# A change to a kernel

A Trainium2 kernel in raw Bass for eight cores. Each change is traced through the code before it is run; then its result is given, and at the end why.

## The inputs

From the reference program:

~~~python
kernel_name = 'mk_decoder_preln_d1_seqx_r4_006ba0'
~~~

The reference program's inputs, by name, type and shape, before any split over the cores:

~~~text
x: float32 [32, 128, 512]
ctx_512: float32 [32, 128, 128]
L0_attn_W_in: float32 [512, 1536]
L0_attn_b_in: float32 [1536]
L0_attn_W_out: float32 [512, 512]
L0_attn_b_out: float32 [512]
L0_attn_gamma: float32 [512]
L0_attn_beta: float32 [512]
L0_ffn_W_r: float32 [8, 512]
L0_ffn_b_r: float32 [8]
L0_ffn_W1: float32 [2048, 512]
L0_ffn_b1: float32 [2048]
L0_ffn_W2: float32 [512, 2048]
L0_ffn_b2: float32 [512]
L0_ffn_A1: float32 [8, 8, 512]
L0_ffn_B1: float32 [8, 2048, 8]
L0_ffn_A2: float32 [8, 8, 2048]
L0_ffn_B2: float32 [8, 512, 8]
~~~

## The kernel

This version passes the check below. Parts that the changes do not touch are left out, as marked.

~~~python
from contextlib import ExitStack
import numpy as np
import concourse.bass as bass
from concourse import mybir
F32 = mybir.dt.float32
F16 = mybir.dt.float16
ALU = mybir.AluOpType
ACT = mybir.ActivationFunctionType
AX = mybir.AxisListType
NCORES = 8
P = 128
BATCH, S, D = 32, 128, 512
ROWS = BATCH // NCORES
GB = 2
NG = ROWS // GB
T = GB * S
KC = D // P
F = 2048
FC = F // P
NH, KVH, DH = 32, 8, 16
HPG = NH // KVH
PAIRS = NH // 2
SLOT = 64
NE, R = 8, 8
ER = NE * R
# ... lines 26 to 33 left out
SW = 2.0 ** 10
# ... lines 35 to 38 left out
RING = 8
# ... lines 40 to 42 left out
    def __init__(self, sem, per_group, by=1):
        self.sem, self.per_group, self.by = sem, per_group, by
    def count(self, g, k=None):
        k = self.per_group if k is None else k
        return g * (self.per_group * self.by) + k * self.by
class Chain:
    def __init__(self, eng, sig):
        self.eng, self.sig, self.g, self.n = eng, sig, 0, 0
# ... lines 51 to 55 left out
    def link(self, instruction):
        self.step(instruction)
        self.eng.wait_ge(self.sig.sem, self.sig.count(self.g, self.n))
    def end(self):
        assert self.n == self.sig.per_group, (self.sig.sem, self.n)
def build(nc, x_d, keys_d, ctx_d, kconst_d, w_in_d, cols_d, b_kv_d, w_out_d, b_out_d,
          a1r_d, b_r_d, w1t_d, w2t_d, b2_d, b1t_d, a2t_d, b2t_d, rope_d, kd_d, out_d):
    ctx = ExitStack()
    with ctx:
        def sb(name, shape, dt=F32):
            return ctx.enter_context(nc.sbuf_tensor(name, shape, dt))
        def sem(name):
            return ctx.enter_context(nc.semaphore(name))
        def sig(name, per_group, by=1):
            return Signal(sem(name), per_group, by)
# ... lines 71 to 77 left out
        a2 = sb("a2", [P, FC, 2, ER], F16)
        lb1h = sb("lb1h", [P, F], F16)
        lb1l = sb("lb1l", [P, F], F16)
        lb2h = sb("lb2h", [P, D], F16)
        lb2l = sb("lb2l", [P, D], F16)
# ... lines 83 to 90 left out
        cos, sin = rope[:, 0, :], rope[:, 1, :]
        idf = sb("idf", [P, P])
        idb = sb("idb", [P, P], F16)
# ... lines 94 to 99 left out
        def part_b(i, n=1):
            return region_b[:, i:i + n, :].rearrange("p a n -> p (a n)")
        X = sb("X", [P, NG, GB, D])
# ... lines 103 to 117 left out
        ffn_scratch = sb("ffn_scratch", [P, 1536])
        rot = [[t.rearrange("p (i h n) -> p i h n", i=2, h=2) for t in (part_b(7), r1)] for r1 in (ffn_scratch[:, 0:1024], part_b(4))]
        EX = sb("EX", [P, 2, HPG * P])
        prs = [t.bitcast(F16).rearrange("p (b h n) -> p b h n", b=GB, h=2)
               for t in (EX[:, :, :].rearrange("p b n -> p (b n)"), part_b(5))]
# ... lines 123 to 127 left out
        QA0 = sb("QA0", [P, GB, KC, S])
        QA = [QA0, part_b(6).rearrange("p (b k t) -> p b k t", b=GB, k=KC)]
        qas0 = sb("qas0", [P, 2, KC, T], F16)
        qas = [qas0, halves(part_b(1))]
# ... lines 132 to 138 stand in the diff
        QxT = [[pairs(KV0[:, 0, :, :].rearrange("p h n -> p (h n)")), pairs(t)]
               for t in (ffn_scratch[:, 0:1024], part_b(6))]
        ex = [EX[:, 0, :], EX[:, 1, :], *(Q2[:, i, :] for i in range(2)),
              KV0[:, 1, 0, :], ffn_scratch[:, 1024:1536], *(part_b(4)[:, i * D:(i + 1) * D] for i in range(2))]
        OT = [qas0[:, i].rearrange("p k t -> p (k t)").bitcast(F32) for i in range(2)]
        keys = part_b(6)[:, 0:ROWS * S].rearrange("p (r t) -> p r t", r=ROWS)
        khl = part_b(6)[:, ROWS * S:].bitcast(F16).rearrange("p (a r t) -> p a r t", a=2, r=ROWS)
        kx = sb("kx", [P, GB, KVH, 2, P], F16)
        vst = KV0[:, 1, 0, 0:GB * P].rearrange("p (b n) -> p b n", b=GB)
        vf = sb("vf", [P, GB, KVH, 2 * DH])
        Qx0 = sb("Qx0", [P, NH, SLOT], F16)
        Qx = [Qx0[:, :, :], XN[:, :, :].rearrange("p b n -> p (b n)").bitcast(F16).rearrange("p (h e) -> p h e", h=NH)]
# ... lines 151 to 156 left out
        lg = sb("lg", [P, GB, NE])
        top = sb("top", [P, 5, GB])
        sel = sb("sel", [P, 8, GB, NE])
# ... lines 160 to 163 left out
        both = sb("both", [P, GB])
        routing = sb("routing", [P, 6 * GB * P // 2])
        zf = routing[:, 0:2 * GB * ER].rearrange("p (b k e) -> p b k e", b=GB, k=2)
        zz = routing[:, 2 * GB * ER:4 * GB * ER].bitcast(F16).rearrange("p (b k h e) -> p b k h e", b=GB, k=2, h=2)
        drho = routing[:, 4 * GB * ER:4 * GB * ER + GB * P].rearrange("p (b n) -> p b n", b=GB)
# ... lines 169 to 179 stand in the diff
        stages += [(i, 2 * D, D) for i in range(KC)]
        stages += [(0, 0, KC * U1W), (0, KC * U1W, D), (0, KC * U1W + D, FC * ER)]
        stages += [(i, 0, 2048) for i in range(KC)]
        banks = [ctx.enter_context(nc.psum_tensor(f"bank{i}", [P, 512], F32)) for i in range(8)]
# ... lines 184 to 190 stand in the diff
        A_B = [AB[3], UB]
        O_B = [AB[0], UB]
        Y_B = [[AB[4], AB[3]], [FB[0], FB[1]]]
# ... lines 194 to 225 left out
        rot_done = [sig(f"kv_of_row{b}_rotated", 1) for b in range(GB)]
# ... lines 227 to 283 left out
        pool_x = sig("pool_step_x", 2 * GB)
        f1_ps = sig("hidden1_in_psum", FC)
        h1_rdy = sig("hidden1_ready", FC)
# ... lines 287 to 307 stand in the diff
        pieces = []
        for k in range(KC):
            pieces.append(([((0, P), w_in_v[:, k, D:])], (2 * D,), w_in[:, 0, k, D:], w_in[:, 1, k, D:], SW))
        for k in range(KC):
            pieces.append(([((0, P), w_in_v[:, k, 0:D])], (D,), w_in[:, 0, k, 0:D], w_in[:, 1, k, 0:D], SW))
        pieces.append(([((0, P), w_out_d.rearrange("(k p) n -> p k n", p=P))], (KC, D), w_out[:, 0], w_out[:, 1], SW))
        pieces.append(([((0, P), a1r_d.rearrange("(k p) n -> p k n", p=P))], (KC, U1W), a1r[:, :, 0, :], a1r[:, :, 1, :], SW))
        pieces.append(([((0, ER), b2t_d), ((ER, P), b2t_d)], (D,), lb2h[:, :], lb2l[:, :], LORA_SCALE * SW))
        pieces.append(([((0, P), a2t_d.rearrange("(c p) n -> p c n", p=P))], (FC, ER), a2[:, :, 0, :], a2[:, :, 1, :], SW))
        pieces.append(([((0, ER), b1t_d), ((ER, P), b1t_d)], (F,), lb1h[:, :], lb1l[:, :], LORA_SCALE * SW))
        for k in range(KC):
            pieces.append(([((0, P), w1_v[:, k, :])], (F,), w1[:, 0, k, :], w1[:, 1, k, :], SW))
# ... lines 320 to 326 left out
        def staged(i, rows=P):
            shape = pieces[i][1]
            place, first, _ = stages[slot_of[i]]
# ... lines 330 to 333 left out
        def split_before(i):
            place, first, n = stages[slot_of[i]]
# ... lines 336 to 345 left out
        def _(sp):
            def load_piece(i):
                if i >= BEFORE_W2:
                    sp.wait_ge(x1_rdy.sem, x1_rdy.count(NG - 1))
                if split_before(i):
                    wait_split(sp, split_before(i))
                for (r0, r1), src in pieces[i][0]:
                    sp.dma_start(staged(i)[r0:r1], src).then_inc(s_stage[slot_of[i]], 16)
            def spread_keys(g):
                for a in range(2):
                    for i, part in enumerate((0, 0, 1)):
                        at = a * SLOT + i * DH
                        sp.dma_start(kx[at:at + DH, :, :, a, :],
                                     kd_d[part, g * GB:(g + 1) * GB].rearrange("b (g d) t -> d b g t", d=DH)).then_inc(kx_in.sem, 16)
            def store_max(g, b):
                sp.wait_ge(mT_rdy.sem, mT_rdy.count(g, b + 1))
                for a in range(2):
                    for i in range(2):
                        at = a * SLOT + 3 * DH + i
                        sp.dma_start(QxT[g][b][at:at + 1, :, :], mT[a * PAIRS:(a + 1) * PAIRS, b, i, :]).then_inc(mT_in[b].sem, 16)
            sp.dma_start(cols[:, :], cols_d).then_inc(s_cols, 16)
            sp.dma_start(X[:, 0, :, :], x_d[0:GB].rearrange("b s d -> s b d")).then_inc(x_in[0], 16)
            for i in range(KC):
                load_piece(i)
            sp.dma_start(X[:, 1, :, :], x_d[GB:2 * GB].rearrange("b s d -> s b d")).then_inc(x_in[1], 16)
            sp.dma_start(bkv[:, :], b_kv_d.partition_broadcast(P)).then_inc(s_bkv, 16)
            for i in range(KC, W_OUT):
                load_piece(i)
            sp.dma_start(rope[:, :, :], rope_d).then_inc(s_rope, 16)
            load_piece(W_OUT)
            sp.dma_start(keys[:, :, :], keys_d.rearrange("b n t -> n b t")).then_inc(s_kc, 16)
            sp.dma_start(bout[:, :], b_out_d.partition_broadcast(P)).then_inc(s_rows, 16)
            sp.dma_start(b2b[:, :], b2_d.partition_broadcast(P)).then_inc(s_rows, 16)
            sp.dma_start(brb[:, :], b_r_d.partition_broadcast(P)).then_inc(s_rows, 16)
            for i in range(W_OUT + 1, W_OUT + 6):
                load_piece(i)
            sp.wait_ge(s_khi, 1)
            sp.wait_ge(s_klo, 1)
            sp.dma_start(kd_d.rearrange("a b n t -> n a b t"), khl[:, :, :, :]).then_inc(s_kd, 16)
            sp.wait_ge(s_const, N_CONST)
            for a in range(2):
                at = a * SLOT + 3 * DH
                sp.dma_start(kx[at:at + DH, :, :, a, :], kconst_d).then_inc(s_kconst, 16)
            sp.wait_ge(s_kd, 16)
            spread_keys(0)
            sp.wait_ge(pr_hi.sem, pr_hi.count(0))
            sp.wait_ge(pr_lo.sem, pr_lo.count(0))
            sp.dma_start(vst, ctx_d[0:GB].rearrange("b t n -> t b n")).then_inc(v_in.sem, 16)
            load_piece(W_OUT + 6)
            store_max(0, 0)
# ... lines 396 to 401 stand in the diff
            sp.dma_start(vst, ctx_d[GB:2 * GB].rearrange("b t n -> t b n")).then_inc(v_in.sem, 16)
            for i in range(BEFORE_W2, n_pieces):
                load_piece(i)
            for b in range(GB):
                store_max(1, b)
            for g in range(NG):
                for b in range(GB):
                    sp.wait_ge(out_rdy.sem, out_rdy.count(g, b + 1))
                    sp.dma_start(out_d[g * GB + b], OUT[:, b, :]).then_inc(out_st.sem, 16)
            sp.wait_ge(out_st.sem, out_st.count(NG - 1))
        @block.gpsimd
        def _(pool):
            for i, v in enumerate((EPS, -0.5, -1.0, SA)):
                pool.memset(small[:, i, :], v).then_inc(s_pconst, 1)
            pool.memset(idf[:, :], 0.0).then_inc(s_pconst, 1)
            pool.memset(idb[:, :], 0.0).then_inc(s_pconst, 1)
# ... lines 418 to 435 left out
            def norm_scales(g):
# ... lines 437 to 447 left out
                pool.tensor_tensor(n[:, 6, :], n[:, 0, :], ones[:, 0:GB], ALU.add).then_inc(base1.sem, 1)
                n1.end()
            def add_bout(g, b):
                pool.wait_ge(base_rdy.sem, base_rdy.count(g, b + 1))
                pool.tensor_tensor(X[:, g, b, :], X[:, g, b, :], bout[:, :], ALU.add).then_inc(bo_added.sem, 1)
# ... lines 453 to 462 left out
            def rotate_sum(g, b):
# ... lines 464 to 466 left out
                pool.tensor_tensor(kv, by_cos, by_sin, ALU.add).then_inc(rot_done[b].sem, 1)
                pool.wait_ge(rot_done[b].sem, rot_done[b].count(g))
                pool.tensor_tensor(KV[g][:, b, 0, :], KV[g][:, b, 0, :], KV[g][:, b, 1, :], ALU.mult).then_inc(pr_rdy[b].sem, 1)
            def token_weights(g, b):
                w = wn[:, g, b:b + 1]
                pool.wait_ge(norms.sem, norms.count(g, 2 * (b + 1)))
                l1.link(pool.tensor_tensor(w, ss[:, g, b, 0:1], ss[:, g, b, 1:2], ALU.mult))
                l1.link(pool.tensor_tensor(w, w, small[:, 1, 0:1], ALU.pow))
                pool.tensor_tensor(w, w, small[:, 3, 0:1], ALU.mult).then_inc(wn_rdy.sem, 1)
            def query_norm(g, b):
                pool.wait_ge(stats2.sem, stats2.count(g, b + 1))
                rsqrt(xc, nrm[:, g, 8, b:b + 1], mv[:, g, 1, b, 1:2], nrm[:, g, 7, b:b + 1]).then_inc(norm2.sem, 1)
# ... lines 479 to 490 stand in the diff
            pool.wait_ge(s_rope, 16)
            l1.begin(0)
# ... lines 493 to 519 left out
            ffn_norm(0, 0)
            ffn_norm(0, 1)
            xc.end()
# ... lines 523 to 535 stand in the diff
            act.activation(ones16[:, :], ones[:, 0:1], ACT.Copy).then_inc(s_ones16, 1)
            def scale_weights(i):
                act.wait_ge(s_stage[slot_of[i]], stage_count(i))
                act.activation(staged(i), staged(i), ACT.Copy, scale=pieces[i][4]).then_inc(s_scaled, 1)
            def high_weights(i):
# ... lines 541 to 544 left out
                act.activation(pieces[i][2], staged(i), ACT.Copy, scale=1.0 if i in POOL_PIECES else pieces[i][4]).then_inc(s_hi, 1)
            def scale_xn(g, b):
                act.wait_ge(xnT_ps.sem, xnT_ps.count(g, b + 1))
                for k in range(KC):
                    cs = slice(k * P, (k + 1) * P)
                    last = act.activation(xn1[g][:, b, cs], TURN_B[g][b][:, cs], ACT.Identity, scale=gamma[:, k:k + 1], bias=beta[:, k:k + 1])
                last.then_inc(xg_rdy.sem, 1)
            def make_base(g):
                act.wait_ge(base1.sem, base1.count(g))
                act.wait_ge(pool_n1.sem, pool_n1.count(g))
                for b in range(GB):
                    act.wait_ge(xn_rdy.sem, xn_rdy.count(g, b + 1))
                    act.activation(X[:, g, b, :], X[:, g, b, :], ACT.Identity, scale=nrm[:, g, 6, b:b + 1], bias=nrm[:, g, 5, b:b + 1]).then_inc(base_rdy.sem, 1)
            def high_xn(g, b):
                act.wait_ge(xg_rdy.sem, xg_rdy.count(g, b + 1))
                act.activation(xnT[g][:, 0, :, b * S:(b + 1) * S], xn1[g][:, b, :].rearrange("p (k t) -> p k t", k=KC), ACT.Copy, scale=SX).then_inc(xn_hi.sem, 1)
# ... lines 561 to 565 left out
            def high_product(g, b):
                act.wait_ge(pr_rdy[b].sem, pr_rdy[b].count(g))
                act.wait_ge(wn_rdy.sem, wn_rdy.count(g, b + 1))
                act.activation(prs[g][:, b, 0, :], KV[g][:, b, 0, :], ACT.Copy, scale=wn[:, g, b:b + 1]).then_inc(pr_hi.sem, 1)
            def scale_q(g, b):
                act.wait_ge(a_rdy.sem, a_rdy.count(g, b + 1))
                act.wait_ge(q_ps.sem, q_ps.count(g))
                for c in range(KC):
                    src = Q_B[g][c // 2][:, (c % 2) * T + b * S:(c % 2) * T + (b + 1) * S]
                    act.activation(QA[g][:, b, c, :], src, ACT.Identity,
                                   scale=acol[:, g, b, c:c + 1], bias=bqa[:, g, b, c:c + 1]).then_inc(qa_rdy.sem, 1)
            def high_keys():
                act.wait_ge(s_kc, 16)
                act.activation(khl[:, 0], keys[:, :, :], ACT.Copy, scale=SQ).then_inc(s_khi, 1)
            def high_values(g, b):
# ... lines 581 to 583 left out
                act.activation(vf[:, b, :, 0:DH], vst[:, b, :].rearrange("p (g e) -> p g e", g=KVH), ACT.Copy).then_inc(v_rdy.sem, 1)
            def high_query(g, b):
# ... lines 586 to 589 left out
                act.activation(Qx[b].rearrange("p h (s e) -> p h s e", e=DH)[:, :, 0:3:2, :],
                               Q2[:, b, :].rearrange("p (h e) -> p h e", h=NH).unsqueeze(2).to_broadcast([P, NH, 2, DH]), ACT.Copy, scale=SQ).then_inc(qx_hi.sem, 1)
            def second_queries(g, b):
                act.wait_ge(qxT_ps.sem, qxT_ps.count(g, 2 * b + 2))
                src = AB[2][:, :].bitcast(F16).rearrange("p (q t) -> p q t", t=P)
                act.activation(QxT[g][b][:, PAIRS // 2:, :], src, ACT.Copy).then_inc(qxT_b.sem, 1)
            def exps(g, b, u):
# ... lines 597 to 604 left out
                act.activation(ex[n % RING], AB[1 + u % 2][:, :], ACT.Exp, scale=SCORE_SCALE / (SQ * SQ), bias=lnsa[:, :]).then_inc(ex_rdy.sem, 1)
            def copy_values(g, b, h):
# ... lines 607 to 609 left out
                act.activation(OT[h], AB[3 + h][:, :], ACT.Copy).then_inc(ot_rdy.sem, 1)
            def high_h3(g, b):
                act.wait_ge(h3T_ps.sem, h3T_ps.count(g, b + 1))
                act.activation(h3T[:, 0, :, b * S:(b + 1) * S], AB[b][:, :].rearrange("p (k t) -> p k t", k=KC), ACT.Copy, scale=SX).then_inc(h3_hi.sem, 1)
            def router_exps(g):
                act.wait_ge(top_rdy.sem, top_rdy.count(g))
                for b in range(GB):
                    act.activation(sel[:, 7, b, :], lg[:, b, :], ACT.Exp, bias=top[:, 1, b:b + 1], accum_out=sume[:, b:b + 1]).then_inc(rho_rdy.sem, 1)
                    act.activation(rho[:, b:b + 1], top[:, 2, b:b + 1], ACT.Exp, bias=top[:, 1, b:b + 1]).then_inc(rho_rdy.sem, 1)
            def gelu(g, c, out, product, done, read):
                act.wait_ge(product.sem, product.count(g, c + 1))
                if c >= 2:
# ... lines 622 to 631 stand in the diff
            high_weights(1)
            act.wait_ge(s_cols, 16)
            scale_xn(0, 0)
# ... lines 635 to 725 left out
        def _(dve):
# ... lines 727 to 732 left out
            for e in range(NE):
                dve.memset(descend[:, e:e + 1], float(NE - e)).then_inc(s_const, 1)
            dve.wait_ge(s_cols, 16)
            dve.wait_ge(s_const, N_CONST)
            l1, xc, ff, turned = Chain(dve, dve_l1), Chain(dve, dve_x), Chain(dve, dve_ff), Chain(dve, dve_rot)
            def low_weights(i, part=0, parts=1):
                loads, shape, hi, lo, scale = pieces[i]
# ... lines 740 to 745 left out
            def low_keys():
                dve.wait_ge(s_khi, 1)
                dve.scalar_tensor_tensor(khl[:, 1], keys[:, :, :], SQ, khl[:, 0], ALU.mult, ALU.subtract).then_inc(s_klo, 1)
# ... lines 749 to 756 left out
            def norm_x(g):
                dve.wait_ge(norm1.sem, norm1.count(g))
                for b in range(GB):
                    dve.tensor_scalar(xn1[g][:, b, :], X[:, g, b, :], mv[:, g, 0, b, 0:1], nrm[:, g, 4, b:b + 1], ALU.subtract, ALU.mult).then_inc(xn_rdy.sem, 1)
            def low_xn(g, b):
                dve.wait_ge(xn_hi.sem, xn_hi.count(g, b + 1))
                bs = slice(b * S, (b + 1) * S)
                dve.scalar_tensor_tensor(xnT[g][:, 1, :, bs], xn1[g][:, b, :].rearrange("p (k t) -> p k t", k=KC), SX, xnT[g][:, 0, :, bs], ALU.mult, ALU.subtract).then_inc(xn_lo.sem, 1)
            def bias_kv(g, b):
                dve.wait_ge(s_bkv, 16)
                dve.wait_ge(kv_ps.sem, kv_ps.count(g, b + 1))
                for h in range(2):
                    dve.scalar_tensor_tensor(KV[g][:, b, h, :], KV_B[g][b][h][:, :], 1.0 / (SX * SW), bkv[:, h * D:(h + 1) * D], ALU.mult, ALU.add).then_inc(kv_rdy.sem, 1)
            def rotate(g, b):
# ... lines 771 to 781 left out
                dve.tensor_tensor(kv, by_cos, by_sin, ALU.add).then_inc(rot_done[b].sem, 1)
                dve.wait_ge(rot_done[b].sem, rot_done[b].count(g))
                dve.tensor_tensor(KV[g][:, b, 0, :], KV[g][:, b, 0, :], KV[g][:, b, 1, :], ALU.mult).then_inc(pr_rdy[b].sem, 1)
            def low_product(g, b):
                dve.wait_ge(pr_hi.sem, pr_hi.count(g, b + 1))
                dve.scalar_tensor_tensor(prs[g][:, b, 1, :], KV[g][:, b, 0, :], wn[:, g, b:b + 1], prs[g][:, b, 0, :], ALU.mult, ALU.subtract).then_inc(pr_lo.sem, 1)
# ... lines 788 to 793 left out
            def split_qa(g, b):
                bs = slice(b * S, (b + 1) * S)
                dve.wait_ge(qa_rdy.sem, qa_rdy.count(g, KC * (b + 1)))
                dve.tensor_copy(qas[g][:, 0, :, bs], QA[g][:, b]).then_inc(qa_hi.sem, 1)
                dve.wait_ge(qa_hi.sem, qa_hi.count(g, b + 1))
                dve.tensor_tensor(qas[g][:, 1, :, bs], QA[g][:, b], qas[g][:, 0, :, bs], ALU.subtract).then_inc(qa_lo.sem, 1)
            def make_x1(g, b):
                dve.wait_ge(y_ps.sem, y_ps.count(g, b + 1))
                dve.wait_ge(bo_added.sem, bo_added.count(g, b + 1))
                dve.scalar_tensor_tensor(X[:, g, b, :], Y_B[g][b][:, :], 1.0 / (SQ * SW), X[:, g, b, :], ALU.mult, ALU.add).then_inc(x1_rdy.sem, 1)
# ... lines 804 to 806 left out
            def make_query(g, b):
                dve.wait_ge(norm2.sem, norm2.count(g, b + 1))
                dve.tensor_scalar(Q2[:, b, :], X[:, g, b, :], mv[:, g, 1, b, 0:1], nrm[:, g, 8, b:b + 1], ALU.subtract, ALU.mult).then_inc(q2_rdy.sem, 1)
            def low_query(g, b):
# ... lines 811 to 816 left out
                dve.scalar_tensor_tensor(Qx[b][:, :, DH:2 * DH], Q2[:, b, :].rearrange("p (h e) -> p h e", h=NH), SQ, Qx[b][:, :, 0:DH], ALU.mult, ALU.subtract).then_inc(qx_lo.sem, 1)
            def first_queries(g, b):
                dve.wait_ge(qxT_ps.sem, qxT_ps.count(g, 2 * b + 1))
                src = AB[1][:, :].bitcast(F16).rearrange("p (q t) -> p q t", t=P)
                dve.tensor_copy(QxT[g][b][:, 0:PAIRS // 2, :], src).then_inc(qxT_a.sem, 1)
            def take_max(g, b, u):
                dve.wait_ge(sc_ps.sem, sc_ps.count(g, KVH * b + u + 1))
                dve.tensor_reduce(negm[:, b, :, 2 * u:2 * u + 2].rearrange("p a q -> p q a"), AB[3 + u % 2][:, :].rearrange("p (q a t) -> p q a t", q=2, a=2),
                                  AX.X, ALU.max, negate=True).then_inc(max_done.sem, 1)
            def split_max(g, b):
# ... lines 827 to 829 left out
                dve.scalar_tensor_tensor(mT[:, b, 1, :], rows, 1.0 / SM, mT[:, b, 0, :], ALU.mult, ALU.subtract).then_inc(mT_rdy.sem, 1)
            def divide_values(g, b, h):
# ... lines 832 to 835 left out
                dve.tensor_tensor(ON[:, h, :].rearrange("t (p g e) -> t p g e", p=HPG, g=HPG), acc[:, :, :, 0:DH],
                                  sums.to_broadcast([P, HPG, HPG, DH]), ALU.mult).then_inc(on_rdy.sem, 1)
            def add_attention(g, b, h):
                dve.wait_ge(on_rdy.sem, on_rdy.count(g, 2 * b + h + 1))
                half = slice(h * D // 2, (h + 1) * D // 2)
                dve.tensor_tensor(X[:, g, b, half], X[:, g, b, half], ON[:, h, :], ALU.add).then_inc(x2_rdy.sem, 1)
# ... lines 842 to 844 left out
            def make_h3(g, b):
                dve.wait_ge(norm3.sem, norm3.count(g, b + 1))
                dve.tensor_scalar(XN[:, b, :], X[:, g, b, :], mv[:, g, 2, b, 0:1], nrm[:, g, 9, b:b + 1], ALU.subtract, ALU.mult).then_inc(h3_rdy.sem, 1)
            def low_h3(g, b):
                dve.wait_ge(h3_hi.sem, h3_hi.count(g, b + 1))
                bs = slice(b * S, (b + 1) * S)
                dve.scalar_tensor_tensor(h3T[:, 1, :, bs], AB[b][:, :].rearrange("p (k t) -> p k t", k=KC), SX, h3T[:, 0, :, bs], ALU.mult, ALU.subtract).then_inc(h3_lo.sem, 1)
# ... lines 852 to 861 left out
            def rank(g):
# ... lines 863 to 865 left out
                first_of(lg[:, :, :], top[:, 0, :], sel[:, 2])
                xc.link(dve.scalar_tensor_tensor(sel[:, 3], sel[:, 2], -HUGE, lg[:, :, :], ALU.mult, ALU.add))
                dve.tensor_reduce(top[:, 2, :].unsqueeze(2), sel[:, 3], AX.X, ALU.max).then_inc(top_rdy.sem, 1)
            def route(g):
                dve.wait_ge(top_rdy.sem, top_rdy.count(g))
                first_of(sel[:, 3], top[:, 2, :], sel[:, 4])
                u1 = rt[:, :, 0:ER].rearrange("p b (e r) -> p b e r", r=R)
                def masked(k, m):
                    return dve.tensor_tensor(zf[:, :, k, :].rearrange("p b (e r) -> p b e r", r=R), u1,
                                             sel[:, m].unsqueeze(3).to_broadcast([P, GB, NE, R]), ALU.mult)
                xc.step(masked(0, 2))
                xc.link(dve.tensor_tensor(sel[:, 5], sel[:, 4], sel[:, 2], ALU.subtract))
                xc.link(masked(1, 5))
# ... lines 879 to 884 stand in the diff
            def finish_routing(g):
                dve.wait_ge(zT_ps.sem, zT_ps.count(g))
                dve.tensor_copy(zT[:, :, :], AB[0][:, 0:T].bitcast(F16).rearrange("p (k t) -> p k t", k=2)).then_inc(zT_rdy.sem, 1)
# ... lines 888 to 893 stand in the diff
                ff.link(dve.reciprocal(w1st[:, :], sume[:, :]))
                ff.link(dve.tensor_tensor(both[:, :], rho1[:, :], w1st[:, :], ALU.mult))
                ff.link(dve.tensor_scalar(w1st[:, :], w1st[:, :], 1.0 / (SH * SW), None, ALU.mult))
            def weigh_hidden(g, c):
# ... lines 898 to 905 stand in the diff
                if c >= 2:
                    dve.wait_ge(hs_lo.sem, hs_lo.count(g, c - 1))
                dve.scalar_tensor_tensor(HS[:, s, :], H1[:, s, :], SH, T2[:, s, :], ALU.mult, ALU.add).then_inc(hs_rdy.sem, 1)
            def low_sum(g, c):
                dve.wait_ge(hs_hi.sem, hs_hi.count(g, c + 1))
# ... lines 911 to 931 stand in the diff
                dve.wait_ge(yf_ps.sem, yf_ps.count(g, b + 1))
                dve.wait_ge(b2_added.sem, b2_added.count(g, b + 1))
                dve.scalar_tensor_tensor(OUT[:, b, :], bank[:, :], w1st[:, b:b + 1], X[:, g, b, :], ALU.mult, ALU.add).then_inc(out_rdy.sem, 1)
# ... lines 935 to 1048 left out
            for c in range(FC + 2):
# ... lines 1050 to 1052 left out
                    first_queries(1, c // 2 - 1)
                if c in (10, 14):
                    split_max(1, c // 4 - 2)
# ... lines 1056 to 1061 stand in the diff
                    weigh_hidden(0, c - 1)
                if c in W2_LOW:
                    i, half = divmod(W2_LOW.index(c), 2)
                    low_weights(BEFORE_W2 + i, half, 2)
                if c == FC + 1:
                    for b in range(GB):
                        add_b2(0, b)
# ... lines 1069 to 1076 stand in the diff
                    end_row(1, 0, 1)
                    stats_x2(1, 0)
                if n == 13:
# ... lines 1080 to 1093 left out
            xc.end()
            ff.end()
            finish_routing(1)
# ... lines 1097 to 1102 stand in the diff
                    weigh_hidden(1, c - 1)
# ... lines 1104 to 1110 stand in the diff
        @block.tensor
        def _(pe):
            AHEAD = 3
            LAG = 4
            PASSES = ((0, 0), (0, 1), (1, 0))
            mm = pe.matmul
            def keep_warm(bank, count):
                for _ in range(count):
                    mm(bank[:, 0:P], idb[:, :], idb[:, :], start=True, stop=True)
            def turn(src, b, bank, src_count, done):
                pe.wait_ge(*src_count)
                for k in range(KC):
                    last = pe.transpose(bank[:, k * P:(k + 1) * P], src[:, b, k * P:(k + 1) * P], idf[:, :])
                last.then_inc(done.sem, 1)
# ... lines 1125 to 1134 left out
            def project_kv(g, b, half):
# ... lines 1136 to 1142 left out
                bs = slice(b * S, (b + 1) * S)
                for k in range(2 * half, 2 * half + 2):
                    if g == 0:
                        wait_split(pe, k + 1)
                    for xp in range(2):
                        for h in range(2):
                            for wp in range(2 - xp):
                                last = mm(out[h][:, :], xnT[g][:, xp, k, bs], w_in[:, wp, k, (1 + h) * D:(2 + h) * D],
                                          start=(k == 0 and xp == 0 and wp == 0), stop=(k == KC - 1 and xp == 1),
                                          skip_group_check=True)
                if half == 1:
                    last.then_inc(kv_ps.sem, 1)
            def project_q(g, c):
# ... lines 1156 to 1160 left out
                for k in range(KC):
                    for xp, wp in PASSES:
                        last = mm(Q_B[g][c // 2][:, (c % 2) * T:(c % 2 + 1) * T], w_in[:, wp, k, c * P:(c + 1) * P], xnT[g][:, xp, k, :],
                                  start=(k == 0 and (xp, wp) == PASSES[0]), stop=(k == KC - 1 and (xp, wp) == PASSES[-1]))
                if c % 2 == 1:
                    last.then_inc(q_ps.sem, 1)
            def sum_tokens(g, b):
# ... lines 1168 to 1173 left out
                for c in range(KC):
                    col = b * KC + c
                    for part in range(2):
                        last = mm(A_B[g][:, col:col + 1], prs[g][:, b, part, c * P:(c + 1) * P], ones16[:, :], start=(part == 0), stop=(part == 1))
                last.then_inc(a_ps.sem, 1)
            def project_y(g, b, chunks):
# ... lines 1180 to 1188 left out
                for c in chunks:
                    for xp, wp in PASSES:
                        last = mm(Y_B[g][b][:, :], qas[g][:, xp, c, b * S:(b + 1) * S], w_out[:, wp, c, :],
                                  start=(c == 0 and (xp, wp) == PASSES[0]), stop=(c == KC - 1 and (xp, wp) == PASSES[-1]))
                if chunks[-1] == KC - 1:
                    last.then_inc(y_ps.sem, 1)
            def turn_queries(g, b):
# ... lines 1196 to 1204 left out
                for q in range(PAIRS):
                    dst = AB[1 + q // 8][:, :].bitcast(F16)[:, (q % 8) * P:(q % 8 + 1) * P]
                    last = pe.transpose(dst, Qx[b][:, 2 * q:2 * q + 2, :].rearrange("p h e -> p (h e)"), idb[:, :])
                    if q % 8 == 7:
                        last.then_inc(qxT_ps.sem, 1)
# ... lines 1210 to 1214 left out
            def scores_for_max(g, b, u):
                n = KVH * b + u
                bank = AB[3 + u % 2]
# ... lines 1218 to 1229 left out
                for q in range(2):
                    last = mm(bank[:, q * 2 * P:(q + 1) * 2 * P], QxT[g][b][:, 2 * u + q, :],
                              kx[:, b, u, :, :].rearrange("p h t -> p (h t)"), start=True, stop=True)
                last.then_inc(sc_ps.sem, 1)
            def shifted_scores(g, b, u):
# ... lines 1235 to 1241 left out
                for a in range(2):
                    last = mm(AB[1 + u % 2][:, a * 2 * P:(a + 1) * 2 * P], kx[:, b, u, a, :],
                              QxT[g][b][:, 2 * u:2 * u + 2, :].rearrange("p q t -> p (q t)"), start=True, stop=True)
                last.then_inc(st_ps.sem, 1)
            def weigh_values(g, b, h):
# ... lines 1247 to 1253 left out
                for i in range(HPG):
                    last = mm(AB[3 + h][i * 2 * DH:(i + 1) * 2 * DH, :], vf[:, b, HPG * h + i, :], ex[(n + i) % RING], start=True, stop=True, skip_group_check=True)
                last.then_inc(pv_done.sem, 1)
            def turn_values(g, b, h):
# ... lines 1258 to 1260 left out
                elif g == 0:
                    if b:
                        pe.wait_ge(a_rdy.sem, a_rdy.count(1))
# ... lines 1264 to 1270 stand in the diff
                    for q in range(2):
                        at, src = (2 * q + a) * P, (2 * a + q) * P
                        last = pe.transpose(O_B[b][:, at:at + P], OT[h][:, src:src + P], idf[:, :])
                last.then_inc(o_ps.sem, 1)
            def adapter_and_router(g, b):
                pe.wait_ge(h3_lo.sem, h3_lo.count(g, b + 1))
                at = b * 2 * U1W
                bs = slice(b * S, (b + 1) * S)
                for k in range(KC):
                    mm(AB[0][:, at:at + 2 * U1W], h3T[:, 0, k, bs], a1r[:, k, :, :].rearrange("p h w -> p (h w)"),
                       start=(k == 0), stop=False, skip_group_check=True)
                    last = mm(AB[0][:, at:at + U1W], h3T[:, 1, k, bs], a1r[:, k, 0, :], start=False, stop=(k == KC - 1), skip_group_check=True)
                last.then_inc(u1_ps.sem, 1)
            def turn_routing(g):
                pe.wait_ge(zz_rdy.sem, zz_rdy.count(g))
                for k in range(2):
                    for b in range(GB):
                        dst = AB[0][:, 0:T].bitcast(F16)[:, (k * GB + b) * S:(k * GB + b + 1) * S]
                        last = pe.transpose(dst, zz[:, b, k].rearrange("p h e -> p (h e)"), idb[:, :])
                last.then_inc(zT_ps.sem, 1)
                pe.wait_ge(drho_rdy.sem, drho_rdy.count(g))
# ... lines 1292 to 1297 stand in the diff
                    if g == 0:
                        wait_split(pe, BEFORE_W2)
                        pe.wait_ge(x1_rdy.sem, x1_rdy.count(1))
# ... lines 1301 to 1304 left out
                cs = slice(c * P, (c + 1) * P)
                for k in range(KC):
                    for xp, wp in PASSES:
                        mm(HB[g][c][:, 0:T], w1[:, wp, k, cs], h3T[:, xp, k, :], start=(k == 0 and (xp, wp) == PASSES[0]), stop=False,
                           skip_group_check=True)
            def adapter_in(g, c, k):
                cs = slice(c * P, (c + 1) * P)
                mm(HB[g][c][:, 0:T], lb1h[:, cs], zT[:, k, :], start=False, stop=False, skip_group_check=True)
                return mm(HB[g][c][:, 0:T], lb1l[:, cs], zT[:, k, :], start=False, stop=True, skip_group_check=True)
# ... lines 1314 to 1316 left out
                    pe.wait_ge(rhoB_rdy.sem, rhoB_rdy.count(g))
                adapter_in(g, c, 0).then_inc(f1_ps.sem, 1)
# ... lines 1319 to 1340 stand in the diff
                for xp, wp in PASSES:
                    mm(bank[:, :], hs[:, xp, c, b * S:(b + 1) * S], w2[:, wp, c, :], start=(c == 0 and (xp, wp) == PASSES[0]), stop=False,
                       skip_group_check=True)
# ... lines 1344 to 1351 left out
                width_chunk(b, FB[b], c)
            def width_out_last(g, c):
                pe.wait_ge(hs_hi.sem, hs_hi.count(g, c + 1))
# ... lines 1355 to 1370 stand in the diff
            turn_xn(0, 0)
            turn_xn(0, 1)
            keep_warm(AB[0], WARM_UP[1])
# ... lines 1374 to 1424 left out
            turn_h3(0, 1)
            adapter_and_router(0, 1)
            for c in range(AHEAD):
# ... lines 1428 to 1433 stand in the diff
                for _ in range(count):
                    b, c = w2_steps.pop(0)
                    width_out(0, b, c)
                    if c == FC - 1:
                        adapter_up(0, b, FB[b])
            for c in range(FC + 2):
                at = divmod(2 * (c - 4), KVH)
                if AHEAD + 3 <= c < FC:
                    hidden(0, c)
                if 4 <= c < 12:
                    scores_for_max(1, *at)
# ... lines 1445 to 1458 left out
                if 4 <= c < 12:
                    scores_for_max(1, at[0], at[1] + 1)
                if c in (2, 4):
# ... lines 1462 to 1469 stand in the diff
            w2_next(W2_BESIDE[0])
            for n in range(GB * KVH + LAG):
# ... lines 1472 to 1475 left out
                if n in TURN_AT:
                    turn_values(1, *divmod(TURN_AT.index(n), 2))
# ... lines 1478 to 1485 stand in the diff
            adapter_and_router(1, 0)
            w2_next(W2_BESIDE[2])
            turn_h3(1, 1)
            w2_next(W2_BESIDE[3])
            adapter_and_router(1, 1)
            w2_next(len(w2_steps))
# ... lines 1492 to 1497 stand in the diff
                if c == 0:
                    first_hidden(1, 0)
# ... lines 1500 to 1513 left out
            second_down(1, FC - 1)
            for c in range(FC - 2, FC):
# ... lines 1516 to 1526 stand in the diff
WEIGH_AT = (5, 9, 13, 16)
EVAC_AT = (6, 10, 14)
# ... lines 1529 to 1575 left out
~~~

## The check

Each version is built for the chip and then run in the instruction-level simulator with its race detector on. The run must end, and the outputs must be finite and agree with the reference within bounds. A version can fail by a data race, a semaphore race, a deadlock, NaN or inf, wrong values, a read of memory that it has not written, or a refusal by the build. The simulator fills memory that was never written with NaN and refuses most reads of bytes that still belong to an earlier tile.

## Change 1, to the kernel above

~~~diff
--- before.py
+++ after.py
@@ -132,7 +132,6 @@
         Q2 = QA0[:, :, :, :].rearrange("p b k t -> p b (k t)")
         ON = KV0[:, 1, 1, :].rearrange("p (h n) -> p h n", h=2)
         T2 = ffn_scratch[:, 0:512].rearrange("p (s t) -> p s t", s=2)
-        t2s = ffn_scratch[:, 512:1024].bitcast(F16).rearrange("p (s a t) -> p s a t", s=2, a=2)
         HS = ffn_scratch[:, 1024:1536].rearrange("p (s t) -> p s t", s=2)
         def pairs(flat):
             return flat.bitcast(F16).rearrange("p (q t) -> p q t", t=P)
@@ -169,11 +168,12 @@
         zT = sb("zT", [P, 2, T], F16)
         rhoB = sb("rhoB", [P, T])
         hs = sb("hs", [P, 2, FC, T], F16)
-        u2, us, z2f, z2g = (T2[:, i // 2, (i % 2) * GB * ER:(i % 2 + 1) * GB * ER].rearrange("p (b e) -> p b e", b=GB)
-                            for i in range(4))
-        z2s = sin[:, 0:GB * ER].bitcast(F16).rearrange("p (b h e) -> p b h e", b=GB, h=2)
-        z2T = cos[:, 0:GB * P // 2].bitcast(F16).rearrange("p (b t) -> p b t", b=GB)
+        z2f = T2[:, 0, :]
+        z2T = cos.bitcast(F16).rearrange("p (a t) -> p a t", a=2)
+        maskT = sin[:, 0:T // 2].bitcast(F16)
+        masks = sin[:, T // 2:].bitcast(F16).rearrange("p (b k e) -> p b k e", b=GB, k=2)
         hs_flat = hs[:, :, :, :].rearrange("p a c t -> p (a c t)").bitcast(F32)
+        a2f = part_b(7).rearrange("p (c e) -> p c e", c=FC)
         places = [hs_flat[:, 0:2048], hs_flat[:, 2048:4096], part_b(0, 2), part_b(2, 2), part_b(4, 2)]
         stages = [(i, 0, 2048) for i in range(5)]
         stages[:KC] = [(i, 0, 2 * D) for i in range(KC)]
@@ -184,7 +184,7 @@
         FB, UB, AB = banks[0:2], banks[2], banks[3:8]
         YL = AB[0:2]
         HB = [[FB[0], AB[3], AB[4], FB[1]] + [(third, FB[0], FB[1])[(c - 4) % 3] for c in range(4, FC)] for third in (AB[0], AB[2])]
-        UBv = UB[:, :].rearrange("p (b h e) -> p b h e", b=4, h=2)
+        MASK_B = UB[:, T:].bitcast(F16)[:, 0:T]
         TURN_B = [[FB[0], FB[1]], [FB[0], FB[1]]]
         KV_B = [[[AB[3], AB[4]], [UB, AB[0]]], [[FB[0], FB[1]], [UB, AB[0]]]]
         Q_B = [[AB[1], AB[2]], [FB[0], FB[1]]]
@@ -287,21 +287,21 @@
         f2_ps = sig("hidden2_in_psum", FC)
         h2_rdy = sig("hidden2_ready", FC)
         t2_rdy = sig("weighted2_ready", FC)
-        t2_hi = sig("weighted2_high", FC)
-        t2_lo = sig("weighted2_low", FC)
         hs_rdy = sig("hidden_sum_ready", FC)
         hs_hi = sig("hidden_sum_high", FC)
         hs_lo = sig("hidden_sum_low", FC)
+        s_a2f = sem("adapter_down_in_fp32_loaded")
         u2_used = sig("u2_product_done", FC)
         us_ps = sig("u2_and_us_in_psum", 1)
         z2_rdy = sig("z2_parts_ready", 1)
-        z2T_ps = sig("z2T_in_psum", 1)
-        z2T_rdy = sig("z2T_ready", 1)
+        mk_rdy = sig("expert_masks_ready", 2)
+        mk_ps = sig("expert_masks_in_psum", 1)
+        mkT_rdy = sig("expert_masks_turned", 1)
         yf_ps = sig("ffn_out_in_psum", GB)
         b2_added = sig("b2_added", GB)
         out_rdy = sig("out_ready", GB)
         out_st = sig("out_stored", GB, 16)
-        dve_ff = sig("vector_step_ffn", 9)
+        dve_ff = sig("vector_step_ffn", 6)
         w_in_v = w_in_d.rearrange("(k p) n -> p k n", p=P)
         w1_v = w1t_d.rearrange("(k p) n -> p k n", p=P)
         w2_v = w2t_d.rearrange("(c p) n -> p c n", p=P)
@@ -396,6 +396,8 @@
             load_piece(W_OUT + 7)
             store_max(0, 1)
             load_piece(W_OUT + 8)
+            sp.wait_ge(rot_done[0].sem, rot_done[0].count(1))
+            sp.dma_start(a2f, a2t_d.rearrange("(c p) n -> p c n", p=P)).then_inc(s_a2f, 16)
             sp.wait_ge(st_ps.sem, st_ps.count(0))
             spread_keys(1)
             sp.wait_ge(pv_done.sem, pv_done.count(0))
@@ -479,12 +481,6 @@
             def ffn_norm(g, b):
                 pool.wait_ge(stats3.sem, stats3.count(g, b + 1))
                 rsqrt(xc, nrm[:, g, 9, b:b + 1], mv[:, g, 2, b, 1:2], nrm[:, g, 10, b:b + 1]).then_inc(norm3.sem, 1)
-            def low_weighted(g, c):
-                pool.wait_ge(t2_hi.sem, t2_hi.count(g, c + 1))
-                if c >= 2:
-                    pool.wait_ge(u2_used.sem, u2_used.count(g, c - 1))
-                s = c % 2
-                pool.tensor_tensor(t2s[:, s, 1, :], T2[:, s, :], t2s[:, s, 0, :], ALU.subtract).then_inc(t2_lo.sem, 1)
             pool.wait_ge(s_const, N_CONST)
             norm_scales(0)
             norm_scales(1)
@@ -523,13 +519,9 @@
             xc.begin(1)
             for b in range(GB):
                 query_norm(1, b)
-            for c in range(FC):
-                low_weighted(0, c)
             ffn_norm(1, 0)
             ffn_norm(1, 1)
             xc.end()
-            for c in range(FC):
-                low_weighted(1, c)
         @block.scalar
         def _(act):
             act.wait_ge(s_const, 1)
@@ -622,10 +614,6 @@
                     act.wait_ge(read.sem, read.count(g, c - 1))
                 act.activation(out[:, c % 2, :], HB[g][c][:, 0:T], ACT.Gelu_apprx_tanh, bias=b1c[:, c:c + 1], scale=1.0 / (SX * SW)).then_inc(done.sem, 1)
             def high_hidden(g, c):
-                act.wait_ge(t2_rdy.sem, t2_rdy.count(g, c + 1))
-                if c >= 2:
-                    act.wait_ge(u2_used.sem, u2_used.count(g, c - 1))
-                act.activation(t2s[:, c % 2, 0, :], T2[:, c % 2, :], ACT.Copy).then_inc(t2_hi.sem, 1)
                 act.wait_ge(hs_rdy.sem, hs_rdy.count(g, c + 1))
                 act.activation(hs[:, 0, c, :], HS[:, c % 2, :], ACT.Copy).then_inc(hs_hi.sem, 1)
             high_weights(0)
@@ -879,6 +867,9 @@
                 xc.link(dve.tensor_scalar(zz[:, :, :, 0, :], zf[:, :, :, :], 1.0 / SW, None, ALU.mult))
                 dve.scalar_tensor_tensor(zz[:, :, :, 1, :].rearrange("p b k e -> p (b k) e"), zf[:, :, :, :].rearrange("p b k e -> p (b k) e"), 1.0 / SW,
                                          zz[:, :, :, 0, :].rearrange("p b k e -> p (b k) e"), ALU.mult, ALU.subtract).then_inc(zz_rdy.sem, 1)
+                for k, (m, scale) in enumerate(((5, 1.0), (2, 1.0 / SW))):
+                    dve.tensor_scalar(masks[:, :, k, :].rearrange("p b (e r) -> p b e r", r=R), sel[:, m].unsqueeze(3).to_broadcast([P, GB, NE, R]),
+                                      scale, None, ALU.mult).then_inc(mk_rdy.sem, 1)
                 dve.wait_ge(rho_rdy.sem, rho_rdy.count(g))
                 for b in range(GB):
                     dve.tensor_scalar(drho[:, b, :], idf[:, :], rho[:, b:b + 1], None, ALU.mult).then_inc(drho_rdy.sem, 1)
@@ -888,6 +879,9 @@
                 dve.wait_ge(rho_ps.sem, rho_ps.count(g))
                 dve.tensor_scalar(rhoB[:, :], AB[1][:, 0:T], SH, None, ALU.mult).then_inc(rhoB_rdy.sem, 1)
                 dve.wait_ge(rhoB_rdy.sem, rhoB_rdy.count(g))
+            def keep_masks(g):
+                dve.wait_ge(mk_ps.sem, mk_ps.count(g))
+                dve.tensor_copy(maskT, MASK_B).then_inc(mkT_rdy.sem, 1)
             def expert_weights(g):
                 ff.begin(g)
                 ff.step(dve.tensor_scalar(rho1[:, :], rho[:, :], 1.0, None, ALU.add))
@@ -898,8 +892,7 @@
                 s = c % 2
                 dve.wait_ge(h2_rdy.sem, h2_rdy.count(g, c + 1))
                 if c >= 2:
-                    dve.wait_ge(t2_hi.sem, t2_hi.count(g, c - 1))
-                    dve.wait_ge(t2_lo.sem, t2_lo.count(g, c - 1))
+                    dve.wait_ge(u2_used.sem, u2_used.count(g, c - 1))
                 dve.tensor_tensor(T2[:, s, :], H2[:, s, :], rhoB[:, :], ALU.mult).then_inc(t2_rdy.sem, 1)
                 dve.wait_ge(t2_rdy.sem, t2_rdy.count(g, c + 1))
                 dve.wait_ge(h1_rdy.sem, h1_rdy.count(g, c + 1))
@@ -911,21 +904,11 @@
                 dve.tensor_tensor(hs[:, 1, c, :], HS[:, c % 2, :], hs[:, 0, c, :], ALU.subtract).then_inc(hs_lo.sem, 1)
             def adapter_out(g):
                 dve.wait_ge(us_ps.sem, us_ps.count(g))
-                dve.wait_ge(t2_lo.sem, t2_lo.count(g))
-                dve.wait_ge(hs_rdy.sem, hs_rdy.count(g))
-                ff.link(dve.tensor_reduce(T2[:, 0, :].rearrange("p (b e) -> p b e", e=ER).unsqueeze(3),
-                                          UBv.rearrange("p b h e -> p b e h"), AX.X, ALU.add))
-                def masked(dst, src, m):
-                    return dve.tensor_tensor(dst.rearrange("p b (e r) -> p b e r", r=R), src.rearrange("p b (e r) -> p b e r", r=R),
-                                             sel[:, m].unsqueeze(3).to_broadcast([P, GB, NE, R]), ALU.mult)
-                ff.link(masked(z2f[:, :, :], us[:, :, :], 2))
-                ff.link(masked(z2g[:, :, :], u2[:, :, :], 5))
-                ff.link(dve.tensor_tensor(z2f[:, :, :], z2f[:, :, :], z2g[:, :, :], ALU.add))
-                ff.link(dve.tensor_scalar(z2s[:, :, 0, :], z2f[:, :, :], 1.0 / SW, None, ALU.mult))
-                dve.scalar_tensor_tensor(z2s[:, :, 1, :], z2f[:, :, :], 1.0 / SW, z2s[:, :, 0, :], ALU.mult, ALU.subtract).then_inc(z2_rdy.sem, 1)
-            def keep_z2(g):
-                dve.wait_ge(z2T_ps.sem, z2T_ps.count(g))
-                dve.tensor_copy(z2T[:, :, :], UB[:, 0:GB * S // 2].bitcast(F16).rearrange("p (b t) -> p b t", b=GB)).then_inc(z2T_rdy.sem, 1)
+                dve.wait_ge(u2_used.sem, u2_used.count(g))
+                dve.wait_ge(mkT_rdy.sem, mkT_rdy.count(g))
+                ff.link(dve.tensor_tensor(z2f, UB[:, 0:T], maskT, ALU.mult))
+                ff.link(dve.tensor_copy(z2T[:, 0, :], z2f))
+                dve.tensor_tensor(z2T[:, 1, :], z2f, z2T[:, 0, :], ALU.subtract).then_inc(z2_rdy.sem, 1)
             def add_b2(g, b):
                 dve.scalar_tensor_tensor(X[:, g, b, :], b2b[:, :], both[:, b:b + 1], X[:, g, b, :], ALU.mult, ALU.add).then_inc(b2_added.sem, 1)
             def output(g, b, bank):
@@ -1056,6 +1039,8 @@
                 if 4 <= c < 12:
                     for u in (2 * (c % 4), 2 * (c % 4) + 1):
                         take_max(1, c // 4 - 1, u)
+                if c == 2:
+                    keep_masks(0)
                 if c >= 2:
                     low_sum(0, c - 2)
                 if 1 <= c <= FC:
@@ -1069,8 +1054,6 @@
             for n in range(GB * KVH):
                 if n == 4:
                     adapter_out(0)
-                if n == 8:
-                    keep_z2(0)
                 if n == 7:
                     end_row(1, 0, 0)
                 if n == 11:
@@ -1097,6 +1080,8 @@
             dve.wait_ge(out_st.sem, out_st.count(0))
             expert_weights(1)
             for c in range(FC + 2):
+                if c == 2:
+                    keep_masks(1)
                 if c >= 2:
                     low_sum(1, c - 2)
                 if 1 <= c <= FC:
@@ -1104,7 +1089,6 @@
                 if c in (4, 6):
                     add_b2(1, (c - 4) // 2)
             adapter_out(1)
-            keep_z2(1)
             for b in range(GB):
                 output(1, b, YL[b])
             ff.end()
@@ -1264,7 +1248,7 @@
                     else:
                         pe.wait_ge(kv_rdy.sem, kv_rdy.count(1))
                 elif b:
-                    pe.wait_ge(z2T_rdy.sem, z2T_rdy.count(0))
+                    pe.wait_ge(z2_rdy.sem, z2_rdy.count(0))
                 else:
                     pe.wait_ge(h2_rdy.sem, h2_rdy.count(0))
                 for a in range(2):
@@ -1292,6 +1276,11 @@
                 for b in range(GB):
                     last = mm(AB[1][:, b * S:(b + 1) * S], ones[:, :], drho[:, b, :], start=True, stop=True)
                 last.then_inc(rho_ps.sem, 1)
+            def turn_masks(g):
+                pe.wait_ge(mk_rdy.sem, mk_rdy.count(g))
+                for b in range(GB):
+                    last = pe.transpose(MASK_B[:, b * S:(b + 1) * S], masks[:, b].rearrange("p k e -> p (k e)"), idb[:, :])
+                last.then_inc(mk_ps.sem, 1)
             def hidden(g, c):
                 if c == 0:
                     pe.wait_ge(h3_lo.sem, h3_lo.count(g))
@@ -1319,22 +1308,18 @@
             def second_hidden(g, c):
                 pe.wait_ge(h1_rdy.sem, h1_rdy.count(g, c + 1))
                 adapter_in(g, c, 1).then_inc(f2_ps.sem, 1)
-            def down(c, at, hi, lo, first):
-                mm(UB[:, at:at + 2 * ER], hi, a2[:, c, :, :].rearrange("p h e -> p (h e)"), start=first, stop=False, skip_group_check=True)
-                return mm(UB[:, at:at + ER], lo, a2[:, c, 0, :], start=False, stop=(c == FC - 1), skip_group_check=True)
             def second_down(g, c):
-                pe.wait_ge(t2_lo.sem, t2_lo.count(g, c + 1))
-                pe.wait_ge(t2_hi.sem, t2_hi.count(g, c + 1))
-                for b in range(GB):
-                    bs = slice(b * S, (b + 1) * S)
-                    last = down(c, b * 2 * ER, t2s[:, c % 2, 0, bs], t2s[:, c % 2, 1, bs], c == 0 and b == 0)
-                last.then_inc(u2_used.sem, 1)
+                pe.wait_ge(t2_rdy.sem, t2_rdy.count(g, c + 1))
+                if c == 0:
+                    pe.wait_ge(s_a2f, 16)
+                    pe.wait_ge(mkT_rdy.sem, mkT_rdy.count(g))
+                mm(UB[0:ER, 0:T], a2f[:, c, :], T2[:, c % 2, :], start=(c == 0), stop=(c == FC - 1), skip_group_check=True).then_inc(u2_used.sem, 1)
             def sum_down(g, c):
                 pe.wait_ge(hs_lo.sem, hs_lo.count(g, c + 1))
                 pe.wait_ge(hs_hi.sem, hs_hi.count(g, c + 1))
-                for b in range(GB):
-                    bs = slice(b * S, (b + 1) * S)
-                    last = down(c, (2 + b) * 2 * ER, hs[:, 0, c, bs], hs[:, 1, c, bs], False)
+                for xp, wp in PASSES:
+                    last = mm(UB[ER:P, 0:T], a2[:, c, wp, :], hs[:, xp, c, :], start=(c == 0 and (xp, wp) == PASSES[0]),
+                              stop=(c == FC - 1 and (xp, wp) == PASSES[-1]), skip_group_check=True)
                 if c == FC - 1:
                     last.then_inc(us_ps.sem, 1)
             def width_chunk(b, bank, c):
@@ -1355,16 +1340,12 @@
                 pe.wait_ge(hs_lo.sem, hs_lo.count(g, c + 1))
                 for b in range(GB):
                     width_chunk(b, YL[b], c)
-            def turn_z2(g):
+            def adapter_up(g, b, bank):
                 pe.wait_ge(z2_rdy.sem, z2_rdy.count(g))
-                for b in range(GB):
-                    dst = UB[:, 0:GB * S // 2].bitcast(F16)[:, b * S:(b + 1) * S]
-                    last = pe.transpose(dst, z2s[:, b].rearrange("p h e -> p (h e)"), idb[:, :])
-                last.then_inc(z2T_ps.sem, 1)
-            def adapter_up(g, b, bank):
-                pe.wait_ge(z2T_rdy.sem, z2T_rdy.count(g))
-                mm(bank[:, :], z2T[:, b, :], lb2h[:, :], start=False, stop=False, skip_group_check=True)
-                mm(bank[:, :], z2T[:, b, :], lb2l[:, :], start=False, stop=True, skip_group_check=True).then_inc(yf_ps.sem, 1)
+                bs = slice(b * S, (b + 1) * S)
+                for xp, wp in PASSES:
+                    last = mm(bank[:, :], z2T[:, xp, bs], (lb2h, lb2l)[wp][:, :], start=False, stop=((xp, wp) == PASSES[-1]), skip_group_check=True)
+                last.then_inc(yf_ps.sem, 1)
             pe.wait_ge(s_pconst, N_PCONST)
             pe.wait_ge(s_const, N_CONST)
             keep_warm(AB[0], WARM_UP[0])
@@ -1428,6 +1409,7 @@
                 hidden(0, c)
             keep_warm(AB[1], WARM_UP[2])
             turn_routing(0)
+            turn_masks(0)
             hidden(0, AHEAD)
             w2_steps = [(b, c) for b in range(GB) for c in range(FC)]
             def w2_next(count):
@@ -1462,8 +1444,6 @@
                     turn_queries(1, c // 2 - 1)
                 if c in (9, 13):
                     turn_max(1, c // 4 - 2)
-                if c == 2:
-                    keep_warm(UB, WARM_UP[3])
                 if c == 3:
                     hidden(0, AHEAD + 2)
             second_down(0, FC - 1)
@@ -1478,8 +1458,6 @@
                 if n == 1:
                     for c in range(FC - 2, FC):
                         sum_down(0, c)
-                if n == 6:
-                    turn_z2(0)
                 if n == 17:
                     turn_h3(1, 0)
                 w2_next(W2_BESIDE[1][n])
@@ -1492,6 +1470,7 @@
             for c in range(AHEAD):
                 hidden(1, c)
             turn_routing(1)
+            turn_masks(1)
             for c in range(FC + 2):
                 if AHEAD + 3 <= c < FC:
                     hidden(1, c)
@@ -1516,11 +1495,10 @@
                 sum_down(1, c)
             for c in range(FC - 2, FC):
                 width_out_last(1, c)
-            turn_z2(1)
             for b in range(GB):
                 adapter_up(1, b, YL[b])
 NORM_STEPS = 6
-WARM_UP = (90, 36, 16, 24)
+WARM_UP = (90, 36, 16)
 N_PCONST = 8
 N_CONST = 6 + NE
 N_ROWS = 3
~~~

### Trace

1. The diff in order.
 - `t2s` (ffn_scratch 512:1024) goes away.
 - `z2f` becomes T2 slot 0. `z2T` takes all of cos; `maskT` and `masks` take the two halves of sin.
 - `a2f` is part_b(7).
 - `MASK_B` lies in the upper half of UB, read as fp16.
 - Signals: t2_hi/t2_lo, z2T_ps/z2T_rdy out; s_a2f, mk_rdy (2), mk_ps, mkT_rdy in; dve_ff 9 to 6.
 - SP: a wait on rot_done[0] and a DMA into a2f.
 - Pool and ACT lose their T2 splits.
 - DVE: mask products, keep_masks at c == 2, a shorter adapter_out.
 - PE: turn_masks; fp32 second_down into UB[0:64]; sum_down into UB[64:128]; adapter_up with three passes; keep_warm(UB) removed, WARM_UP one entry shorter.

2. Shapes. cos holds 256 fp32: as fp16 that is 512 = 2 x T, right for `z2T`. sin[:,0:128] gives 256 fp16 for maskT. sin[:,128:] gives 256 fp16 = b2 x k2 x e64. `a2f` needs FC*ER = 16*64 = 1024 fp32; part_b(7) is 1024 wide, as "(i h n)" with 2*2*256 shows. MASK_B covers bytes 1024 to 1535 of the 2 KiB bank, clear of UB[:,0:T] at 0 to 1023. All fit.

3. Operand legality. second_down: stationary [128,64] fp32, moving [128,256] fp32, output 64 partitions x 256. sum_down: fp16 both sides, output starting at partition 64, a legal column tile. turn_masks: in [128,128] fp16, out fp16, unit step, even length, aligned at 0 and 256 bytes. The z2f product has one PSUM input and one SBUF input. Nothing illegal.

4. Accumulation bits in UB. Do two starts in one bank clear each other? As the Trainium skill's PSUM page states, a start clears the bank only over the 32-partition quadrants it writes. second_down's start hits quadrants 0-1, sum_down's hits 2-3. The mask transposes also clear bits, but `turn_masks` is issued before second_down(g,0), and matmuls complete in program order. Each group has one start: `start=(c == 0)` and c == 0 with the first pass. The sums survive.

5. Could PE write UB while DVE reads MASK_B? second_down at c == 0 has `pe.wait_ge(mkT_rdy.sem, mkT_rdy.count(g))`. sum_down(g,0) needs hs_lo(1), made by low_sum(g,0), which DVE issues after keep_masks. Closed by those lines.

6. Does that new wait deadlock? PE's loop runs c to 17 and leaves second_down(0,15) after it, with sum_down 14 and 15 later still; this fits second_down at c-3, first at c = 3. The removed keep_warm(UB) at c == 2 also had to precede it. DVE reaches keep_masks at c = 2 after weigh_hidden(0,0); a first_queries(1,0) before it would need turn_queries(1,0), issued on PE at c = 2, ahead of c = 3. DVE c = 3 runs weigh_hidden(0,2) and waits for u2_used >= 1, met by second_down(0,0), whose t2_rdy came at DVE c = 1. Exact call lines 1445-1458 are left out; the printed tails give no cycle.

7. T2 reuse. T2[:,s] for c >= 2 waits u2_used(c-1): for c = 2 value 1, for c = 15 value 14, each the matmul that read that slot. H2 reuse in gelu rests on its `read` signal, not on t2_hi. z2f overwrites slot 0 after `u2_used.count(g)` = 16. DVE's own read of the slot is covered too: us_ps follows hs_lo(16), hs_hi, hs_rdy(16).

8. UB users before turn_masks. O_B[1] = UB was read by divide_values; PE has already waited h3_lo(g,2), which follows the attention sums. After it, DVE reads UB in adapter_out(0) and turn_values(1,1) writes it: the wait is now z2_rdy, raised by the op after two links, the first of which is the UB read. Ordered.

9. Rope memory. masks(0) and z2T overwrite sin and cos. Are they still needed by rotation of group 1? turn_values(0,1) waits `a_rdy.count(1)`, which follows the group 1 products, and route(0) follows group 0's attention. Next group: route(1) rewrites masks after keep_masks(0) waited mk_ps(0); z2T(1) is rewritten after the group 0 outputs waited yf_ps(0), raised after adapter_up's reads. maskT is written and read on DVE with mkT_rdy waits.

10. Numbers. T2 carries SH; a2f is unscaled, so u2 carries SH with mask 5 at 1.0. us carries SH*SW with mask 2 at 1/SW = 2^-10, exact in fp16. Both rows of z2 carry SH. lb2h/lb2l hold b2t in rows 0:64 and again 64:128 with SW, so the contraction adds u2 and us parts, total SH*SW, matching w1st's 1/(SH*SW). Mask row order k = 0 is sel 5 for rows 0:64: it agrees with UB[0:64]. Values hold.

11. Chain count. expert_weights has one step and three links = 4; adapter_out has 2 links. 6 matches per_group 6. mk_rdy gets two increments per group, matching 2. WARM_UP[3] had only the removed user among the printed lines.

12. The a2f load. Both `rot` sets have part_b(7) as first buffer, so row 0 of group 1 passes through it. SP waits only `rot_done[0]` for 2. Can row 1 still be using those bytes? Row 1 of group 1 uses part_b(4), so even if it is rotated after row 0 and later than this point, the DMA does not race with it. SP has first passed store_max(0,1), i.e. mT_rdy(0,2) from DVE, so any row finished by DVE before split_max(0,1) is covered. Two engines perform rotations (`rotate_sum` on Pool, `rotate` on DVE), with a semaphore per row; waiting on row 0 alone suits row 0 being the last user or the one finished by Pool. ex slots 6 and 7 share part_b(4) with rot[1], so rotation of group 1 must be settled by exps(0,0,6), or that exp must be held, which makes an early rotation plausible. No fault is established.

13. Deadlock through that SP wait? Rotation of row 0 in group 1 needs kv(1), whose printed producers take nothing that SP issues later. spread_keys(1) and the ctx load are only delayed. s_a2f arrives before second_down(0,0), which waits 16. part_b(7) has no other printed user afterwards, so a2f serves group 1 too.

14. Weighing. Bits, scales, counts and waits close on printed lines. The riskiest new access is the DMA into part_b(7) behind `rot_done[0].count(1)`. If it failed, it would be a data race. The forecast is a pass with that reservation.

Verdict before the run: it passes the check (chance of passing: 66 in 100).

### Result

The version passed the check. It also gave the right result on a Trainium2 chip.

## Why change 1 passed

A near version failed with a data race:

~~~text
PsumBankConflict: PSUM bank conflict (core 0): DVE READ(bank2) and the earlier PE WRITE(bank2) both use PSUM bank 2, partitions 0-31, and nothing orders them: the earlier instruction is PE instruction #702 and engine DVE is only synchronized with PE instructions through #646.
Prior Instruction I-2543 :  PE Matmult out=[dt.float32@bank2_set:[[512, 128], [1, 128]]] in=[dt.float16@idb_set:[[128, 128], [1, 128]], dt.float16@idb_set:[[128, 128], [1, 128]]] start_tensor_calc=True stop_tensor_calc=True tile_size=(128, 128) tile_position=(0, 0) 
[cut]
~~~

From that version to this one:

~~~diff
--- before.py
+++ after.py
@@ -1445,6 +1445,4 @@
                 if c in (9, 13):
                     turn_max(1, c // 4 - 2)
-                if c == 2:
-                    keep_warm(UB, WARM_UP[3])
                 if c == 3:
                     hidden(0, AHEAD + 2)
@@ -1501,5 +1499,5 @@
                 adapter_up(1, b, YL[b])
 NORM_STEPS = 6
-WARM_UP = (90, 36, 16, 24)
+WARM_UP = (90, 36, 16)
 N_PCONST = 8
 N_CONST = 6 + NE
~~~

The weakest place is bank 2 (`UB`, `banks[2]`) between the mask transposes and the first `second_down`. DVE runs `dve.tensor_copy(maskT, MASK_B)` after waiting only for `mk_ps`, which `turn_masks` raises. Any later PE write to UB has to wait for that read. `second_down` does so at c == 0 with `pe.wait_ge(mkT_rdy.sem, mkT_rdy.count(g))`, and the first `sum_down` waits for `hs_lo`, which DVE produces after `keep_masks`.

The near version still had `keep_warm(UB, WARM_UP[3])` at c == 2, with no such wait. The message names a PE matmul of `idb` by `idb` into 128 columns of bank2. That matches `keep_warm`. DVE was synchronized with PE only through #646, and the write is #702. The message does not print the DVE instruction. Among the printed DVE reads of UB after `turn_masks`, only the copy in `keep_masks` fits, because the read in `adapter_out` waits for `us_ps`, which PE raises after the warm-up.

Disjoint columns do not help. The skill's PSUM page states the deciding rule: two engines may not use the same bank and 32-partition quadrant at once, whatever the address. `MASK_B` starts at byte 1024 and the warm-up writes bytes 0 to 511, yet they collide.

Before change 1 the same warm-up was safe, because DVE's next printed read of UB, in `adapter_out`, waited for `us_ps`. The near version on a chip: not run.

The trace in hindsight. Step 5 decided it, by naming the waits that hold back `second_down` and `sum_down`. It did not list `keep_warm(UB, ...)` as a third writer. Step 6 mentions that removal only as something that "had to precede" `second_down`, so the hazard shown by the near run went unstated, and step 14 ranked another access as riskiest.

The pass shows no race on `part_b(7)` in the simulator. Step 6 inferred the c-3 placement of `second_down` from the loop tails, with the calls left out. Steps 12 and 13 rest partly on unprinted calls.

To carry over. When a change adds a read of a PSUM bank by another engine, list every PE write to that bank up to the next wait on that read, warm-up matmuls included, and ignore column offsets when judging the conflict.
